# A change to a kernel

A Trainium2 kernel in raw Bass. Each change is traced through the code before it is run; then its result is given, and at the end why.

## The inputs

From the reference program:

~~~python
kernel_name = 'mk_seq_preln_d1_jaxref_r8_549cf1'
_drawn_inputs = setup_inputs
def setup_inputs(seed: int=0):
    np.random.seed(seed)
    _w = jnp.asarray
    def _L0_attn_setup():
        import jax, jax.numpy as jnp
        import numpy as np
        EPS = 1e-05
        HEADS = 16
        DIM_HEAD = 64
        SCALE = DIM_HEAD ** (-0.5)
        def _layernorm(x, g, b):
            mu = jnp.mean(x, axis=-1, keepdims=True)
            var = jnp.var(x, axis=-1, keepdims=True)
            return (x - mu) * jax.lax.rsqrt(var + EPS) * g + b
        key = jax.random.key(seed)
        ks = jax.random.split(key, 4)
        b, n, dim = (2, 256, 128)
        inner = HEADS * DIM_HEAD
        x = jax.random.normal(ks[0], (b, n, dim), dtype=jnp.float32)
        Wq = jax.random.normal(ks[1], (dim, inner), dtype=jnp.float32) * dim ** (-0.5)
        Wkv = jax.random.normal(ks[2], (dim, 2 * DIM_HEAD), dtype=jnp.float32) * dim ** (-0.5)
        Wo = jax.random.normal(ks[3], (inner, dim), dtype=jnp.float32) * inner ** (-0.5)
        return {'x': x, 'ln1_g': jnp.ones((dim,), jnp.float32), 'ln1_b': jnp.zeros((dim,), jnp.float32), 'Wq': Wq, 'Wkv': Wkv, 'Wo': Wo, 'ln2_g': jnp.ones((dim,), jnp.float32), 'ln2_b': jnp.zeros((dim,), jnp.float32)}
    _L0_attn_in = _L0_attn_setup()
    def _L0_ffn_setup():
        import jax, jax.numpy as jnp
        import numpy as np
        H = 128
        F = 512
        E = 8
        TOP_K = 2
        B, S = (1, 256)
        key = jax.random.key(seed)
        k0, k1, k2, k3 = jax.random.split(key, 4)
        hidden_states = jax.random.normal(k0, (B, S, H), dtype=jnp.float32)
        gate_w = jax.random.normal(k1, (E, H), dtype=jnp.float32) * 0.02
        gate_up_w = jax.random.normal(k2, (E, 2 * F, H), dtype=jnp.float32) * 0.02
        down_w = jax.random.normal(k3, (E, H, F), dtype=jnp.float32) * 0.02
        return {'hidden_states': hidden_states, 'gate_w': gate_w, 'gate_up_w': gate_up_w, 'down_w': down_w}
    _L0_ffn_in = _L0_ffn_setup()
    _d = {'L0_attn_x': _L0_attn_in['x'], 'L0_attn_ln1_g': _L0_attn_in['ln1_g'], 'L0_attn_ln1_b': _L0_attn_in['ln1_b'], 'L0_attn_Wq': _L0_attn_in['Wq'], 'L0_attn_Wkv': _L0_attn_in['Wkv'], 'L0_attn_Wo': _L0_attn_in['Wo'], 'L0_attn_ln2_g': _L0_attn_in['ln2_g'], 'L0_attn_ln2_b': _L0_attn_in['ln2_b'], 'L0_ffn_gate_w': _L0_ffn_in['gate_w'], 'L0_ffn_gate_up_w': _L0_ffn_in['gate_up_w'], 'L0_ffn_down_w': _L0_ffn_in['down_w']}
    _x0 = _d['L0_attn_x']
    _d['L0_attn_x'] = jax.random.normal(jax.random.fold_in(jax.random.key(seed), 1), (4, 512, 128), dtype=_x0.dtype)
    del _x0
    return _d
def setup_inputs(seed=0):
    import zlib
    import numpy as np
    out = dict(_drawn_inputs(seed))
    spreads = {'L0_attn_ln1_g': (1.0, 0.2),
     'L0_attn_ln1_b': (0.0, 0.1),
     'L0_attn_ln2_g': (1.0, 0.2),
     'L0_attn_ln2_b': (0.0, 0.1)}
    factors = {'L0_ffn_gate_w': 8.0, 'L0_ffn_gate_up_w': 8.0, 'L0_ffn_down_w': 8.0}
    for name, (base, spread) in spreads.items():
        noise = np.random.default_rng([zlib.crc32(name.encode()), seed]).standard_normal(out[name].shape)
        drawn = base * np.exp(spread * noise) if base else spread * noise
        out[name] = jnp.asarray(drawn.astype(out[name].dtype))
    for name, factor in factors.items():
        out[name] = (out[name] * factor).astype(out[name].dtype)
    return out
~~~

## The kernel

This version passes the check below. Parts that the changes do not touch are left out, as marked.

~~~python
from contextlib import ExitStack
import concourse.bass as bass
from concourse import mybir
F32 = mybir.dt.float32
F32R = mybir.dt.float32r
U32 = mybir.dt.uint32
ALU = mybir.AluOpType
ACT = mybir.ActivationFunctionType
AX_X = mybir.AxisListType.X
P = 128
HEADS = 16
DH = 64
EPS = 1e-5
UH = 8
UP = UH // 2
JT = 4
TOP_K = 2
# ... lines 18 to 22 left out
def attention_schedule(units):
# ... lines 24 to 27 left out
    for n, kind in enumerate(IN_STEPS):
        place(FIRST_V_AT if kind in ("V", "VC") else -1000 + n, 4, kind, 0, 0)
        for b in range(1, units // 2):
            place(2 * slots * (b - 1) + IN_AT[n] + (LATER if b == 1 else 0), 4, kind, b, 0)
    for b in range(units // 2 - 1):
        at, lag = (AFTER_AT, 2) if b < units // 2 - 2 else (LATE_AFTER_AT, 0.25)
        for n, kind in enumerate(AFTER_STEPS):
# ... lines 35 to 37 left out
    for pair in range(units * UP):
        u, p = divmod(pair, UP)
        at = (-30, -11, *FIRST_Q_AT)[pair] if pair < 4 else 8 * pair - 19 - lead
# ... lines 41 to 52 left out
    for u in range(units):
        after = slots * (u + 1)
# ... lines 55 to 62 left out
        else:
            for c, at in enumerate(LAST_SUM_AT):
                place(after + at, 6, "SUM", u, c)
# ... lines 66 to 71 left out
AFTER_AT = (29, 30, 33, 45, 51, 52, 54, 54, 55, 57, 58, 60, 61, 63, 65, 67, 69, 84, 88, 92, 95)
LATE_AFTER_AT = (29, 30, 33, 40, 45, 47, 48, 48, 49, 50, 52, 53, 54, 54.5, 55, 55, 56, 58, 59, 60, 61)
# ... lines 74 to 82 left out
FIRST_Q_AT = (-3, 3)
# ... lines 84 to 88 left out
BUSY = {"start": 20, "K": 8, "MAX": 5, "V": 3, "rows": 1}
# ... lines 90 to 92 left out
SLOT = P
ROW = P + 2
NOWHERE = 1 << 20
LIST_TILES = (9, 8)
FIRST_TILES = sum(LIST_TILES)
# ... lines 98 to 101 left out
AFTER_STEPS = ("YT", "YSTAT", "YADD", "XSTAT", "XNORM", "X3T", "LOGIT", "CHOOSE0", "CHOOSE1", "CHOOSE2",
               "CHOOSE3", "CHOOSE4", "CHOOSE5", "CHOOSE6", "CHOOSE7", "RANK", "PLACE", "LIST0", "LIST1", "LIST2", "LIST3")
def kernel_body(nc, x, ln1_g, ln1_b, wq, wkv, wo, ln2_g, ln2_b, gate_wT, gate_upT, downT,
                              eye, head_rows, sum_rows, low_parts, lower, out):
    NB, S, D = x.shape
    T = NB * S
    TPB = S // P
    E = gate_wT.shape[1]
    F = gate_upT.shape[2] // 2
    FC = F // P
    UNITS = NB * HEADS // UH
    PAIRS = HEADS // 2
    SCALE = float(DH) ** -0.5
    assert D == P and S == 4 * P and JT == TPB and UNITS == 2 * NB
    x_t = x.rearrange("b (p t) d -> b p t d", t=TPB)
    out_t = out.rearrange("b (p t) d -> b p t d", t=TPB)
    sorted_rows = nc.dram_tensor("sorted_rows", [(E + 1) * T, ROW], F32).ap()
    parts = nc.dram_tensor("parts", [TOP_K * T, P], F32).ap()
    NT = (TOP_K * T + E * (SLOT - 1)) // SLOT
    REST = NT - FIRST_TILES
    JS = T // SLOT
# ... lines 123 to 128 stand in the diff
    first_heads = [head for head, _ in shift_heads]
    last_unit = UNITS - 1
    with ExitStack() as whole:
        def sb(stack, name, shape, dt=F32):
            return stack.enter_context(nc.sbuf_tensor(name, shape, dt))
        def ps(stack, name, shape):
# ... lines 135 to 145 left out
        x1 = sb(whole, "x1", [P, NB * TPB, P])
        yT = sb(whole, "yT", [P, S])
# ... lines 148 to 150 left out
        xr = sb(whole, "xr", [P, TOP_K, TPB, ROW])
        ids = sb(whole, "ids", [P, NB, TOP_K, TPB], U32)
        before = sb(whole, "before", [P, P])
        ones = sb(whole, "ones", [P, P])
        bases = sb(whole, "bases", [P, E])
        steps_of = sb(whole, "steps_of", [P, E, JS])
        places = sb(whole, "places", [P, REST])
# ... lines 158 to 160 left out
        tri = sb(whole, "tri", [P, E, E])
# ... lines 162 to 164 left out
        cmp = sb(whole, "cmp", [P, TPB, E, E])
# ... lines 166 to 168 left out
        pick = sb(whole, "pick", [P, TOP_K, TPB, E])
        upto = sb(whole, "upto", [P, TPB + 1, E])
        rank = sb(whole, "rank", [P, TPB, E])
        of_pick = sb(whole, "of_pick", [P, TOP_K, TPB, E])
        share = sb(whole, "share", [P, TOP_K, TPB])
        place_f = sb(whole, "place_f", [P, TOP_K, TPB])
        place_i = sb(whole, "place_i", [P, TOP_K, TPB], U32)
        more = sb(whole, "more", [P, E])
        more_upto = sb(whole, "more_upto", [P, E])
# ... lines 178 to 188 stand in the diff
        sumsel = sb(whole, "sumsel", [P, 3, 32])
        headsel = sb(whole, "headsel", [P, UP, P], F32R)
        sums = sb(whole, "sums", [P, S])
        spread = sb(whole, "spread", [P, SPREAD])
        rinv = sb(whole, "rinv", [P, SPREAD])
        halves = sb(whole, "halves", [P, 2, SPREAD], F32R)
        rhl = sb(whole, "rhl", [P, S], F32R)
        raw = sb(whole, "raw", [P, RAW_SLOTS, S])
        ao = sb(whole, "ao", [P, 2, S])
        wof = sb(whole, "wof", [P, PAIRS, P])
        q_ps = ps(whole, "q_ps", [P, S])
        pv_ps = ps(whole, "pv_ps", [P, S])
        sum_ps = ps(whole, "sum_ps", [P, S])
        y_ps = ps(whole, "y_ps", [P, S])
        assert (NB - 1) % 2 == 1 and E == EXPERTS and S % SLOT == 0
        half_set = sem("half_set")
        idle_set = sem("idle_set")
        x1_in = [sem(f"x1_in{b}") for b in range(NB)]
# ... lines 207 to 233 left out
        tiles_ready = sem("tiles_ready")
        w_in = [sem(f"w_in{e}") for e in range(E)]
        down_mm = sem("down_mm")
        xs_in = [sem(f"xs_in{k}") for k in range(FIRST_TILES)] + [sem(f"xs_pair{n}") for n in range((REST + 1) // 2)]
        def tile_in(k):
            return k if k < FIRST_TILES else FIRST_TILES + (k - FIRST_TILES) // 2
        def tiles_with(k):
            return sum(tile_in(n) == tile_in(k) for n in range(NT))
        count = {"dve": 0, "pool": 0, "ln": 0, "ln_pool": 0, "ln_dve": 0}
        def link(dve, ins):
            ins.then_inc(dve_own, 1)
            count["dve"] += 1
            dve.wait_ge(dve_own, count["dve"])
        def link_pool(pool, ins):
            ins.then_inc(pool_own, 1)
            count["pool"] += 1
            pool.wait_ge(pool_own, count["pool"])
        norm_of = {"STAT0": xn_ready, "YSTAT": y_normed, "XSTAT": x3_ready}
        applied = [(norm_of[kind], b + 2 if kind == "STAT0" else b + 1) for kind, b, _ in
                   [*steps, *((kind, LB, 0) for kind in AFTER_STEPS)] if kind in norm_of]
        def ln_moments(dve, tile):
            if count["ln_dve"]:
                dve.wait_ge(ln_rstd, count["ln_dve"])
# ... lines 257 to 263 left out
        def ln_rsqrt(pool, twice=False):
            scale, add = (1.0 + EPS, EPS * EPS) if twice else (1.0, EPS)
            count["ln_pool"] += 1
            pool.wait_ge(ln_stats, count["ln_pool"])
            if count["ln_pool"] >= 2:
                pool.wait_ge(*applied[count["ln_pool"] - 2])
# ... lines 270 to 272 left out
            nc.gpsimd.tensor_tensor(offset[:, :], neg_mean[:, :], rstd[:, :], ALU.mult).then_inc(ln_rstd, 1)
        def ln_apply(act, dst, src, tiles=range(TPB)):
            count["ln"] += 1
            act.wait_ge(ln_rstd, count["ln"])
# ... lines 277 to 314 left out
        def after_scalar(act, kind, b, bank):
# ... lines 316 to 323 left out
            if kind == "XNORM":
                if b >= 1:
                    act.wait_ge(x3_turned, b)
                    act.wait_ge(x3_copied, b)
                    act.wait_ge(rows_sent, 16 * TOP_K * TPB * b)
                ln_apply(act, xr[:, 0, :, 0:P], x1[:, b * TPB:(b + 1) * TPB, :]).then_inc(x3_ready, 1)
            if kind == "X3T":
                act.wait_ge(x3_turned, b + 1)
                nc.scalar.activation(x3T[:, :], bank[:, :], ACT.Copy).then_inc(x3T_ready, 1)
# ... lines 333 to 337 left out
        def add_offset(pool, b):
            tiles = x1[:, b * TPB:(b + 1) * TPB, :]
            pool.wait_ge(xn_ready, b + 2)
            pool.wait_ge(consts2_in, 64)
            nc.gpsimd.tensor_tensor(tiles, tiles, b2[:, :].unsqueeze(1).broadcast_to([P, TPB, P]),
                                    ALU.add).then_inc(x1_offset, 1)
        def after_gpsimd(pool, kind, b):
            if kind in ("YSTAT", "XSTAT"):
                if b == LB:
                    count["ln_pool"] += 1
                    pool.wait_ge(ln_stats, count["ln_pool"])
# ... lines 349 to 351 left out
            if kind == "YADD" and b < LB:
                pool.wait_ge(y_normed, b + 1)
                pool.wait_ge(x1_offset, b + 1)
                tiles = x1[:, b * TPB:(b + 1) * TPB, :]
                link_pool(pool, nc.gpsimd.tensor_tensor(z[:, :, :], z[:, :, :],
                                                        g2[:, :].unsqueeze(1).broadcast_to([P, TPB, P]), ALU.mult))
                nc.gpsimd.tensor_tensor(tiles, tiles, z[:, :, :], ALU.add).then_inc(y_added, 1)
            if kind == "PLACE":
                if b == 0:
                    pool.wait_ge(rows_filled, 16 * FILLS)
                else:
                    pool.wait_ge(rows_sent, 16 * TOP_K * TPB * b)
# ... lines 364 to 372 left out
        def last_norms(dve, kind, tiles, bank):
            def moments_of(tile):
# ... lines 375 to 380 left out
                nc.vector.tensor_scalar(var_eps[:, :], moments[:, :, 1], EPS, None, ALU.add).then_inc(ln_stats, 1)
                count["ln_dve"] += 1
                link(dve, nc.vector.tensor_scalar(neg_mean[:, :], moments[:, :, 0], -1.0, None, ALU.mult))
            if kind == "YSTAT":
                dve.wait_ge(x3_ready, LB)
                dve.wait_ge(y_added, LB)
                dve.wait_ge(y_turned, NB)
# ... lines 388 to 393 left out
            if kind == "YADD":
                dve.wait_ge(z_ready, NB)
                dve.wait_ge(ln_rstd, count["ln_dve"])
                dve.wait_ge(x1_offset, NB)
# ... lines 398 to 403 left out
            if kind == "XNORM":
                dve.wait_ge(x3_turned, LB)
                dve.wait_ge(x3_copied, LB)
                dve.wait_ge(rows_sent, 16 * TOP_K * TPB * LB)
                dve.wait_ge(ln_rstd, count["ln_dve"])
# ... lines 409 to 412 left out
        def after_vector(dve, kind, b, bank):
            tiles = x1[:, b * TPB:(b + 1) * TPB, :]
            if b == LB:
                last_norms(dve, kind, tiles, bank)
# ... lines 417 to 419 left out
            elif kind == "XSTAT":
                dve.wait_ge(y_added, b + 1)
                ln_moments(dve, tiles)
            if kind == "CHOOSE0":
                logits = bank[:, 0:TPB * E].rearrange("p (t e) -> p t e", e=E)
                dve.wait_ge(logit_mm, b + 1)
                link(dve, nc.vector.tensor_reduce(most[:, :], logits, AX_X, ALU.max))
                nc.vector.tensor_tensor(pr[:, :, :], logits, most[:, :].unsqueeze(2).broadcast_to([P, TPB, E]),
                                        ALU.subtract).then_inc(logit_less, 1)
            if kind == "CHOOSE1":
                dve.wait_ge(prob_exp, b + 1)
                link(dve, nc.vector.tensor_reduce(most[:, :], pr[:, :, :], AX_X, ALU.add))
                link(dve, nc.vector.reciprocal(over[:, :], most[:, :]))
                link(dve, nc.vector.tensor_tensor(pr[:, :, :], pr[:, :, :],
                                                  over[:, :].unsqueeze(2).broadcast_to([P, TPB, E]), ALU.mult))
            if kind == "CHOOSE2":
                other = pr[:, :, :].unsqueeze(2).broadcast_to([P, TPB, E, E])
                this = pr[:, :, :].unsqueeze(3).broadcast_to([P, TPB, E, E])
                nc.vector.tensor_tensor(cmp[:, :, :, :], other, this, ALU.is_gt)
                link(dve, nc.vector.tensor_tensor(eqs[:, :, :, :], other, this, ALU.is_equal))
                link(dve, nc.vector.tensor_tensor(eqs[:, :, :, :], eqs[:, :, :, :],
                                                  tri[:, :, :].unsqueeze(1).broadcast_to([P, TPB, E, E]), ALU.mult))
            if kind == "CHOOSE3":
                link(dve, nc.vector.tensor_tensor(cmp[:, :, :, :], cmp[:, :, :, :], eqs[:, :, :, :], ALU.add))
                link(dve, nc.vector.tensor_reduce(cnt[:, :, :], cmp[:, :, :, :], AX_X, ALU.add))
            if kind == "CHOOSE4":
                if b >= 1:
                    dve.wait_ge(rank_mm, b)
                nc.vector.tensor_scalar(picked[:, :, :], cnt[:, :, :], TOP_K - 0.5, None, ALU.is_lt)
                for n in range(TOP_K):
                    last = nc.vector.tensor_scalar(pick[:, n, :, :], cnt[:, :, :], float(n), None, ALU.is_equal)
# ... lines 451 to 455 left out
                for t in range(TPB):
                    last = nc.vector.tensor_tensor(upto[:, t + 1, :], upto[:, t, :], picked[:, t, :], ALU.add)
# ... lines 458 to 460 left out
            if kind == "CHOOSE5":
                link(dve, nc.vector.tensor_tensor(of_pick[:, :, :, :], pick[:, :, :, :],
                                                  pr[:, :, :].unsqueeze(1).broadcast_to([P, TOP_K, TPB, E]), ALU.mult))
            if kind == "CHOOSE6":
                link(dve, nc.vector.tensor_reduce(share[:, :, :], of_pick[:, :, :, :], AX_X, ALU.add))
                link(dve, nc.vector.tensor_tensor(most[:, :], share[:, 0, :], share[:, 1, :], ALU.add))
            if kind == "CHOOSE7":
                link(dve, nc.vector.reciprocal(over[:, :], most[:, :]))
                nc.vector.tensor_tensor(xr[:, :, :, P], share[:, :, :],
                                        over[:, :].unsqueeze(1).broadcast_to([P, TOP_K, TPB]), ALU.mult)
            if kind == "PLACE":
                dve.wait_ge(rank_mm, b + 1)
                if b == 0:
                    dve.wait_ge(consts_set, 1)
                counted = nc.vector.tensor_tensor(rank[:, :, :], bank[:, 0:TPB * E].rearrange("p (t e) -> p t e", e=E),
                                                  bases[:, :].unsqueeze(1).broadcast_to([P, TPB, E]), ALU.add)
                if b >= LB - 2:
                    link(dve, counted)
                    counted = nc.vector.scalar_tensor_tensor(
# ... lines 480 to 485 stand in the diff
                                                  rank[:, :, :].unsqueeze(1).broadcast_to([P, TOP_K, TPB, E]),
# ... lines 487 to 498 stand in the diff
                if n:
                    link(dve, nc.vector.tensor_tensor(more[:, :], more[:, :], begun[:, 0:E], ALU.subtract))
# ... lines 501 to 537 stand in the diff
        def load_gate_up(sp, e):
            sp.dma_start(raw_w[:, e * 2 * F:(e + 1) * 2 * F], gate_upT[e]).then_inc(w_in[e], 16)
        def load_rows(sp, k, dst):
            at = sp.value_load(tile_at[0:1, 1, k:k + 1], min_val=0, max_val=(E + 1) * T - SLOT)
            sp.dma_start(dst, sorted_rows[bass.ds(at, SLOT), :]).then_inc(xs_in[tile_in(k)], 16)
        names = """wkv_in wq_in wo_in ones_set wkv_split wq_split headsel_set
# ... lines 544 to 557 left out
        def sums_done(eng, heads):
            eng.wait_ge(head_sum, sum(h < heads for h in gpsimd_heads))
            if any(h < heads for h in vector_heads):
                eng.wait_ge(vec_sum, sum(h < heads for h in vector_heads))
        def tail_vector(dve, kind, u, a):
            if kind == "RECIP":
# ... lines 564 to 568 left out
                nc.vector.tensor_tensor(halves[:, 1, :], rinv[:, :], halves[:, 0, :].bitcast(F32),
                                        ALU.subtract).then_inc(recip_done, 1)
            if kind == "NORM":
# ... lines 572 to 576 left out
                nc.vector.tensor_tensor(ao[:, k % 2, :], sum_ps[:, :], raw[:, k % RAW_SLOTS, :],
                                        ALU.mult).then_inc(ao_ready, 1)
        def tail_sync(sp, kind, u):
            if kind == "SPREAD":
# ... lines 581 to 583 left out
                for half in range(2):
                    sp.dma_start(spread[half * P // 2:(half + 1) * P // 2, :],
                                 sums[half:P:32, :]).then_inc(spread_in, 16)
# ... lines 587 to 595 left out
        def tail_scalar(act, kind, u, a):
            if kind == "SUMS":
# ... lines 598 to 600 left out
                nc.scalar.activation(sums[:, :], sum_ps[:, :], ACT.Copy).then_inc(sums_copied, 1)
# ... lines 602 to 607 left out
            if kind == "OUT" and (u * UP + a) % PAIRS == PAIRS - 1:
# ... lines 609 to 614 left out
                nc.scalar.activation(yT[:, :], y_ps[:, :], ACT.Copy).then_inc(y_ready, 1)
# ... lines 616 to 649 left out
        with ExitStack() as att:
# ... lines 651 to 681 left out
            def rows_came(eng, n):
                eng.wait_ge(mrow_in[n % 2], 16 * sum(heads // 2 for _, heads in shift_heads[n % 2:n + 1:2]))
# ... lines 684 to 687 left out
            def _(sp):
                sp.dma_start(x1[:, 0:TPB, :], x_t[0]).then_inc(x1_in[0], 16)
# ... lines 690 to 698 left out
                for half in range(2):
                    for part in range(2):
                        row = part * LOW_ROW + half * UH // 2
                        sp.dma_start(hs_raw[row:row + UH // 2, :, :],
                                     head_rows[half + 2 * part:P:32, :, :]).then_inc(hs_in, 16)
                for b in range(1, NB):
                    sp.dma_start(x1[:, b * TPB:(b + 1) * TPB, :], x_t[b]).then_inc(x1_in[b], 16)
# ... lines 706 to 708 left out
                for kind, u, a in steps:
                    tail_sync(sp, kind, u)
                    if kind == "SHIFT":
# ... lines 712 to 715 left out
                        for h in range(0, heads, 2):
                            slot = (head + h) % Q_SLOTS
                            first = (head % 4 + h) * JT
                            sp.dma_start(q_hm[DH:DH + 1, slot:slot + 2, :].bitcast(F32),
                                         mrow[first:first + 2 * JT, u % 2, :].bitcast(F32)).then_inc(mrow_in[u % 2], 16)
# ... lines 721 to 729 left out
                sp.wait_ge(tiles_ready, 1)
                sp.wait_ge(rows_sent, 16 * TOP_K * TPB * (LB - 1))
# ... lines 732 to 734 left out
            def _(pool):
# ... lines 736 to 738 left out
                def split(raw_ap, high, low, done):
                    link_pool(pool, nc.gpsimd.tensor_scalar(high, raw_ap, 1.0, 1.0, ALU.mult, ALU.mult))
                    nc.gpsimd.tensor_tensor(low, raw_ap, high.bitcast(F32), ALU.subtract).then_inc(done, 1)
# ... lines 742 to 756 left out
                for kind, u, a in steps:
# ... lines 758 to 767 left out
                    if kind == "Q":
# ... lines 769 to 771 left out
                        nc.gpsimd.tensor_scalar(q_hm[0:DH, slots, :], q_hl[0:DH, slots, :].bitcast(F32),
                                                1.0, 1.0, ALU.mult, ALU.mult).then_inc(q_top, 1)
                        if k == 0:
# ... lines 775 to 777 left out
                            for part in range(2):
                                held = slice(part * LOW_ROW, part * LOW_ROW + UH)
                                nc.gpsimd.tensor_scalar(headsel[held, :, :], hs_raw[held, :, :], 1.0, 1.0, ALU.mult,
                                                        ALU.mult).then_inc(headsel_set, 1)
                                pool.wait_ge(headsel_set, part + 1)
                            set_constants(pool)
                    if kind == "EXP" and a % JT == JT - 1:
                        head = u * UH + a // JT
                        if not vector_sums(head):
# ... lines 787 to 790 left out
                            nc.gpsimd.tensor_tensor(fold[:, :, :], prob[:, head % 4, 0:2, :],
                                                    prob[:, head % 4, 2:4, :], ALU.add).then_inc(prob_folded, 1)
# ... lines 793 to 795 left out
                            nc.gpsimd.tensor_tensor(psums[:, head % SUM_SLOTS, :], fold[:, 0, :], fold[:, 1, :],
                                                    ALU.add).then_inc(head_sum, 1)
                    if kind == "XL" and u >= 1:
                        pool.wait_ge(xh_ready, u + 1)
                        nc.gpsimd.tensor_tensor(xl[:, u % 2, :], xnT[:, :], xh[:, u % 2, :].bitcast(F32),
                                                ALU.subtract).then_inc(xl_ready, 1)
# ... lines 802 to 808 left out
            def _(dve):
                nc.vector.memset(kly[DH:DH + 1, :, :].bitcast(F32), 1.0).then_inc(ones_set, 1)
                link(dve, nc.vector.memset(less_max[:, :, :].bitcast(F32), 0.0))
                for kind, u, a in steps:
# ... lines 813 to 822 left out
                    if kind == "XT":
# ... lines 824 to 829 left out
                        nc.vector.tensor_scalar(xnT[:, :], q_ps[:, :], gcol[:, :], bcol[:, :], ALU.mult,
                                                ALU.add).then_inc(xnT_sb, 1)
                    if kind == "XL" and b == 0:
                        dve.wait_ge(xh_ready, 1)
                        nc.vector.tensor_tensor(xl[:, 0, :], xnT[:, :], xh[:, 0, :].bitcast(F32),
                                                ALU.subtract).then_inc(xl_ready, 1)
                    if kind == "KL":
                        dve.wait_ge(kh_ready, b + 1)
                        nc.vector.tensor_tensor(kly[0:DH, b % 2, :], k_bank(b)[0:DH, :],
                                                khh[0:DH, b % 2, :].bitcast(F32),
                                                ALU.subtract).then_inc(kl_ready, 1)
                    if kind == "QLO":
                        for hd in range(2):
                            h = 2 * (u * UP + a) + hd
                            dve.wait_ge(q_hi, h + 1)
                            nc.vector.tensor_tensor(q_hl[DH:P, h % Q_SLOTS, :], q_ps[DH * hd:DH * hd + DH, :],
                                                    q_hl[0:DH, h % Q_SLOTS, :].bitcast(F32),
                                                    ALU.subtract).then_inc(q_lo, 1)
# ... lines 848 to 934 left out
            def _(pe):
# ... lines 936 to 951 left out
                for kind, u, a in steps:
# ... lines 953 to 985 left out
                    if kind == "MAX":
# ... lines 987 to 990 left out
                        if 2 <= k < 12:
                            keep_busy(BUSY["rows"])
# ... lines 993 to 996 left out
                    if kind == "EXP":
# ... lines 998 to 1010 left out
                        keys = slice(jt * P, (jt + 1) * P)
# ... lines 1012 to 1032 left out
                    if (kind, u, a) == ("SUM", last_unit, 1):
                        pe.wait_ge(tiles_ready, 1)
# ... lines 1035 to 1039 left out
        with ExitStack() as moe:
# ... lines 1041 to 1044 left out
            EOW = 16
            xs_first = sb(moe, "xs_first", [P, FIRST_TILES - EARLY_ROWS, ROW])
# ... lines 1047 to 1051 left out
            ht = sb(moe, "ht", [P, 2, F])
            spare = sb(moe, "spare", [P, 1])
            xs_rest = psums[:, :, :].rearrange("p k c -> p (k c)")[:, 0:REST * ROW].rearrange("p (k c) -> p k c", c=ROW)
            eow = raw[:, :, :].rearrange("p k c -> p (k c)")[:, 0:EOW * P].rearrange("p (k c) -> p k c", c=P)
            part_in = raw_w[:, 0:NB * TOP_K * S].rearrange("p (b n t d) -> p b n t d", b=NB, n=TOP_K, t=TPB)
            gate_ps = ps(moe, "gate_ps", [P, 2, F])
# ... lines 1058 to 1064 stand in the diff
                    return xs_early[:, k, :]
                return xs_first[:, k - EARLY_ROWS, :] if k < FIRST_TILES else xs_rest[:, k - FIRST_TILES, :]
            names = """wh_ready wd_in xt_mm xeh_ready xel_ready gate_mm up_mm gelu_done ha_ready ht_mm ht_ready
                eow_ready out_ready out_sent wl_ready wl_pool""".split()
            (wh_ready, wd_in, xt_mm, xeh_ready, xel_ready, gate_mm, up_mm, gelu_done, ha_ready, ht_mm, ht_ready,
             eow_ready, out_ready, out_sent, wl_ready, wl_pool) = [sem(n) for n in names]
            parts_sent = [sem(f"parts_sent{n}") for n in range(EOW)]
            parts_in = [sem(f"parts_in{b}") for b in range(NB)]
            BETWEEN = {"YT": 3, "YSTAT": 3, "YADD": 4, "XSTAT": 4, "XNORM": 5, "X3T": 6, "LOGIT": 6, "CHOOSE0": 6, "CHOOSE1": 7,
                       "CHOOSE2": 7, "CHOOSE3": 8, "CHOOSE4": 8, "RANK": 9, "CHOOSE5": 9,
                       "CHOOSE6": 9, "CHOOSE7": 9, "PLACE": 9, "LIST0": 10, "LIST1": 11,
                       "LIST2": 11, "LIST3": 12}
            SEND_AT = 9
            ROW_SENDS = range(SEND_AT, SEND_AT + TOP_K * TPB * 2 // 3 + 1)
            assert SEND_AT >= BETWEEN["PLACE"] and EOW >= TOP_K * TPB + 4
# ... lines 1080 to 1082 left out
            def results_due(k):
                due = 0
                for turn in range(3, k + 1):
# ... lines 1086 to 1090 left out
                    due = min(due + step, turn - 2, NT)
                return due
            VECTOR_LOW = 3
            def low_gate_up(eng, e, done):
                eng.wait_ge(wh_ready, e + 1)
                cols = slice(e * GU, (e + 1) * GU)
                eng.tensor_tensor(wl[:, cols], raw_w[:, cols], wh[:, cols].bitcast(F32), ALU.subtract).then_inc(done, 1)
            def low_gate_up_pieces(pool, e):
                pool.wait_ge(wh_ready, e + 1)
                for n in range(2):
                    cols = slice(e * GU + n * F, e * GU + (n + 1) * F)
                    nc.gpsimd.tensor_tensor(wl[:, cols], raw_w[:, cols], wh[:, cols].bitcast(F32),
                                            ALU.subtract).then_inc(wl_pool, 1)
# ... lines 1104 to 1109 stand in the diff
                def load_down(e):
                    sp.dma_start(wd[:, e * DN:(e + 1) * DN].rearrange("p (c n) -> p c n", n=P),
                                 downT[e].rearrange("(c p) n -> p c n", p=P)).then_inc(wd_in, 16)
                tail_sync(sp, "SPREAD", last_unit)
                for k in range(EARLY_ROWS, LIST_TILES[0]):
                    if k == EARLY_ROWS + 1:
                        tail_sync(sp, "GATHER", last_unit)
                    if k - EARLY_ROWS < E // 2:
                        load_down(2 * (k - EARLY_ROWS))
                        load_down(2 * (k - EARLY_ROWS) + 1)
                    load_rows(sp, k, rows(k))
                for n, batches in ((1, NB - 1), (2, NB)):
                    first = sum(LIST_TILES[:n])
                    sp.wait_ge(tiles_ready, n + 1)
# ... lines 1124 to 1139 stand in the diff
                    pool.wait_ge(eow_ready, k + 1)
                    nc.gpsimd.indirect_dma_start(
                        out=parts, out_offset=bass.IndirectOffsetOnAxis(ap=rows(k)[:, P + 1:P + 2].bitcast(U32), axis=0),
                        in_=eow[:, k % EOW, :], in_offset=None, bounds_check=TOP_K * T - 1,
                        oob_is_err=False).then_inc(parts_sent[k % EOW], 16)
                for i in range(EARLY_SENDS, TOP_K * TPB):
# ... lines 1146 to 1149 left out
                for k in range(OPEN, NT + 3):
                    pool.wait_ge(eow_ready, k - 2)
                    for kind in between(k):
                        after_gpsimd(pool, kind, LB)
                    if k in ROW_SENDS:
                        for i in range((3 * (k - SEND_AT) + 1) // 2, min((3 * (k - SEND_AT) + 4) // 2, TOP_K * TPB)):
# ... lines 1156 to 1159 left out
            def _(dve):
                def x_low(k):
# ... lines 1162 to 1164 left out
                    nc.vector.tensor_tensor(xel[:, k % 2, :], xt_ps[:, :], xeh[:, k % 2, :].bitcast(F32),
                                            ALU.subtract).then_inc(xel_ready, 1)
                def hidden(k):
                    dve.wait_ge(gelu_done, k + 1)
                    dve.wait_ge(up_mm, k + 1)
                    if k >= 2:
                        dve.wait_ge(ht_mm, k - 1)
                    nc.vector.tensor_tensor(ha[:, k % 2, :], up_ps[:, k % 2, :], gl[:, k % 2, :],
                                            ALU.mult).then_inc(ha_ready, 1)
                def weigh(k):
# ... lines 1175 to 1182 stand in the diff
                low_gate_up(dve, 1, wl_ready)
                tail_vector(dve, "NORM", last_unit, 0)
                low_gate_up(dve, 2, wl_ready)
                tail_vector(dve, "NORM", last_unit, 1)
                hidden(1)
                tail_vector(dve, "NORM", last_unit, 2)
                tail_vector(dve, "NORM", last_unit, 3)
                hidden(2)
                for k in range(OPEN, NT + 3):
                    weigh(k - 3)
                    if RAW_TILES <= k + 1 < NT:
                        x_low(k + 1)
                    if k < NT:
# ... lines 1196 to 1206 stand in the diff
                    gate_up = slice(e * GU, (e + 1) * GU)
                    act.wait_ge(w_in[e], 16)
                    nc.scalar.activation(wh[:, gate_up], raw_w[:, gate_up], ACT.Copy).then_inc(wh_ready, 1)
                def x_high(k):
                    act.wait_ge(xt_mm, k + 1)
                    if k >= 2:
# ... lines 1213 to 1220 left out
                def take_turned(k):
# ... lines 1222 to 1224 left out
                    nc.scalar.activation(ht[:, k % 2, :], ht_ps[:, :], ACT.Copy).then_inc(ht_ready, 1)
# ... lines 1226 to 1245 left out
                for k in range(OPEN, NT + 3):
                    if k + 1 < NT:
                        x_high(k + 1)
                    if k < NT:
                        gelu(k)
                    if 0 <= k - 1 < NT:
# ... lines 1252 to 1257 stand in the diff
                    if k == 0:
                        pe.wait_ge(raw_ready, UNITS * UP)
                    elif k <= RAW_TILES:
                        pe.wait_ge(xeh_ready, k)
                    else:
                        pe.wait_ge(xel_ready, k - RAW_TILES)
                    pe.wait_ge(xs_in[tile_in(k)], 16 * tiles_with(k))
                    nc.tensor.transpose(xt_ps[:, :], rows(k)[:, 0:P], ident[:, :]).then_inc(xt_mm, 1)
                def weights(k, of_each, first, width):
                    return bass.ds(tile_expert[k] * of_each + first, width)
                def times(dst, k, first):
                    cols = weights(k, GU, first, F)
# ... lines 1270 to 1274 left out
                def turn_hidden(k):
                    pe.wait_ge(ha_ready, k + 1)
                    if k >= 1:
                        pe.wait_ge(ht_ready, k)
                    for c in range(FC):
                        part = slice(c * P, (c + 1) * P)
                        last = nc.tensor.transpose(ht_ps[:, part], ha[:, k % 2, part], ident[:, :])
                    last.then_inc(ht_mm, 1)
# ... lines 1283 to 1293 stand in the diff
                    if kind in ("X3T", "LOGIT", "RANK"):
                        pe.wait_ge(*after_bank_read({"X3T": "YT", "LOGIT": "X3T", "RANK": "LOGIT"}[kind], LB))
                    after_tensor(pe, kind, LB, bank)
                def gate(k):
                    if k < RAW_TILES:
                        pe.wait_ge(xeh_ready, k + 1)
# ... lines 1300 to 1338 left out
                for k in range(OPEN, NT + 2):
                    if k + 1 < NT:
                        turn_in(k + 1)
                    if k < NT:
                        if k in (LIST_TILES[0], FIRST_TILES):
                            pe.wait_ge(tiles_ready, 2 if k < FIRST_TILES else 3)
# ... lines 1345 to 1353 left out
                    if 0 <= k - 1 < NT:
# ... lines 1355 to 1370 left out
    for rest in (0, 2):
# ... lines 1372 to 1401 left out
~~~

## The check

Each version is built for the chip and then run in the instruction-level simulator with its race detector on. The run must end, and the outputs must be finite and agree with the reference within bounds. A version can fail by a data race, a semaphore race, a deadlock, NaN or inf, wrong values, a read of memory that it has not written, or a refusal by the build. The simulator fills memory that was never written with NaN and refuses most reads of bytes that still belong to an earlier tile. The race detector takes semaphore waits and drains, with what follows from them, as order. Queue order serves between TensorE's matmuls and transposes, except in the row-tile case below; on another engine it does not order a compute instruction's write after an earlier compute instruction's read, whatever the distance. It also counts as data races, when nothing orders them, two engines on one PSUM bank and 32-partition quadrant, reads included; two matmuls from different row tiles of one tiling mode into one bank and quadrant; and two Pool instructions in which different Q7 cores both read or both write the same 16 partitions, the cores being counted from each operand's start partition. A wait on an engine's compute instruction covers its earlier compute instructions. Most reads of SBUF or PSUM bytes last written under another tensor's name are refused, padding included.

## Change 1, to the kernel above

~~~diff
--- before.py
+++ after.py
@@ -123,6 +123,7 @@
     for count, batches in ((LIST_TILES[0], NB - 2), (FIRST_TILES, NB - 1)):
         assert count * SLOT < TOP_K * batches * S - E * (SLOT - 1) + SLOT
     LB = NB - 1
+    OLD_TILES = TOP_K * LB * S // SLOT + E - 1
     FILLS = (E + 1) * T // S
     steps = attention_schedule(UNITS)
     shift_heads = shifts(UNITS)
@@ -178,11 +179,17 @@
         begun = sb(whole, "begun", [P, E + 1])
         turned_from = sb(whole, "turned_from", [P, E])
         taken = sb(whole, "taken", [P, E])
-        passed = sb(whole, "passed", [P, REST, E])
+        passed = sb(whole, "passed", [P, REST, 2 * E])
         tile_e = sb(whole, "tile_e", [P, REST])
         tile_j = sb(whole, "tile_j", [P, REST])
         tile_at = sb(whole, "tile_at", [P, 2, NT], U32)
         steps_more = sb(whole, "steps_more", [P, E, JS])
+        steps_old = sb(whole, "steps_old", [P, E, JS])
+        lengths = sb(whole, "lengths", [P, 2 * E])
+        ends = sb(whole, "ends", [P, 2 * E])
+        starts = sb(whole, "starts", [P, 2 * E + 1])
+        jumps = sb(whole, "jumps", [P, 2 * E])
+        second = sb(whole, "second", [P, REST])
         raw_w = sb(whole, "raw_w", [P, E * 2 * F])
         xs_early = sb(whole, "xs_early", [P, EARLY_ROWS, ROW])
         psums = sb(whole, "psums", [P, SUM_SLOTS, S])
@@ -480,6 +487,12 @@
                         out=steps_more[:, :, :], in0=steps_of[:, :, :], scalar=float(SLOT - 1 if b < LB else 0),
                         in1=bank[:, TPB * E:(TPB + 1) * E].unsqueeze(2).broadcast_to([P, E, JS]), op0=ALU.add,
                         op1=ALU.is_lt)
+                if b == LB - 1:
+                    link(dve, counted)
+                    counted = nc.vector.scalar_tensor_tensor(
+                        out=steps_old[:, :, :], in0=steps_of[:, :, :], scalar=0.0,
+                        in1=bank[:, TPB * E:(TPB + 1) * E].unsqueeze(2).broadcast_to([P, E, JS]), op0=ALU.add,
+                        op1=ALU.is_lt)
                 counted.then_inc(rank_read, 1)
                 dve.wait_ge(rank_read, b + 1)
                 link(dve, nc.vector.tensor_tensor(of_pick[:, :, :, :], pick[:, :, :, :],
@@ -487,12 +500,13 @@
                                                   ALU.mult))
                 link(dve, nc.vector.tensor_reduce(place_f[:, :, :], of_pick[:, :, :, :], AX_X, ALU.add))
                 nc.vector.tensor_copy(place_i[:, :, :], place_f[:, :, :]).then_inc(place_ready, 1)
-            if kind in ("LIST0", "LIST1", "LIST2", "LIST3") and b >= LB - 2:
+            if kind in ("LIST0", "LIST1", "LIST2", "LIST3") and LB - 2 <= b < LB:
                 list_tiles(dve, kind, b - (LB - 2))
+            if kind in ("LIST0", "LIST1", "LIST2", "LIST3") and b == LB:
+                list_rest(dve, kind)
         def list_tiles(dve, kind, n):
             first = sum(LIST_TILES[:n])
-            rest = n == len(LIST_TILES)
-            count = REST if rest else LIST_TILES[n]
+            count = LIST_TILES[n]
             links = [P, count, E]
             if kind == "LIST0":
                 link(dve, nc.vector.tensor_reduce(more[:, :], steps_more[:, :, :], AX_X, ALU.add))
@@ -501,37 +515,70 @@
                 other = more[:, :].unsqueeze(1).broadcast_to([P, E, E])
                 link(dve, nc.vector.tensor_tensor(cmp[:, 0, :, :], other, tri[:, :, :], ALU.mult))
                 link(dve, nc.vector.tensor_reduce(more_upto[:, :], cmp[:, 0, :, :], AX_X, ALU.add))
-                if not rest:
-                    link(dve, nc.vector.tensor_scalar(taken[:, :], more_upto[:, :], -1.0, float(count), ALU.mult, ALU.add))
-                    link(dve, nc.vector.scalar_tensor_tensor(out=taken[:, :], in0=taken[:, :], scalar=0.0,
-                                                             in1=more[:, :], op0=ALU.max, op1=ALU.min))
+                link(dve, nc.vector.tensor_scalar(taken[:, :], more_upto[:, :], -1.0, float(count), ALU.mult, ALU.add))
+                link(dve, nc.vector.scalar_tensor_tensor(out=taken[:, :], in0=taken[:, :], scalar=0.0,
+                                                         in1=more[:, :], op0=ALU.max, op1=ALU.min))
                 link(dve, nc.vector.tensor_tensor(more_upto[:, :], more_upto[:, :], more[:, :], ALU.add))
             if kind == "LIST1":
-                link(dve, nc.vector.tensor_tensor(passed[:, 0:count, :], more_upto[:, :].unsqueeze(1).broadcast_to(links),
+                link(dve, nc.vector.tensor_tensor(passed[:, 0:count, 0:E], more_upto[:, :].unsqueeze(1).broadcast_to(links),
                                                   places[:, 0:count].unsqueeze(2).broadcast_to(links), ALU.is_le))
-                link(dve, nc.vector.tensor_reduce(tile_e[:, 0:count], passed[:, 0:count, :], AX_X, ALU.add))
+                link(dve, nc.vector.tensor_reduce(tile_e[:, 0:count], passed[:, 0:count, 0:E], AX_X, ALU.add))
                 if n:
                     link(dve, nc.vector.tensor_tensor(turned_from[:, :], begun[:, 1:E + 1], begun[:, 0:E], ALU.subtract))
                     link(dve, nc.vector.tensor_tensor(more[:, :], more[:, :], turned_from[:, :], ALU.subtract))
             if kind == "LIST2":
-                link(dve, nc.vector.tensor_tensor(passed[:, 0:count, :], passed[:, 0:count, :],
+                link(dve, nc.vector.tensor_tensor(passed[:, 0:count, 0:E], passed[:, 0:count, 0:E],
                                                   more[:, :].unsqueeze(1).broadcast_to(links), ALU.mult))
-                link(dve, nc.vector.tensor_reduce(tile_j[:, 0:count], passed[:, 0:count, :], AX_X, ALU.add))
+                link(dve, nc.vector.tensor_reduce(tile_j[:, 0:count], passed[:, 0:count, 0:E], AX_X, ALU.add))
                 link(dve, nc.vector.tensor_tensor(tile_j[:, 0:count], places[:, 0:count], tile_j[:, 0:count], ALU.subtract))
                 if n:
                     link(dve, nc.vector.tensor_tensor(tile_j[:, 0:count], tile_j[:, 0:count],
                                                       begun[:, 0:1].broadcast_to([P, count]), ALU.add))
-                if not rest:
-                    link(dve, nc.vector.tensor_tensor(begun[:, 0:E], begun[:, 0:E], taken[:, :], ALU.add))
+                link(dve, nc.vector.tensor_tensor(begun[:, 0:E], begun[:, 0:E], taken[:, :], ALU.add))
             if kind == "LIST3":
-                link(dve, nc.vector.tensor_scalar(tile_j[:, 0:count], tile_j[:, 0:count], float(JS - 1), float(SLOT), ALU.min,
-                                                  ALU.mult))
-                link(dve, nc.vector.scalar_tensor_tensor(out=tile_j[:, 0:count], in0=tile_e[:, 0:count], scalar=float(T),
-                                                         in1=tile_j[:, 0:count], op0=ALU.mult, op1=ALU.add))
-                link(dve, nc.vector.tensor_scalar(tile_e[:, 0:count], tile_e[:, 0:count], float(E - 1), None, ALU.min))
-                at = slice(first, first + count)
-                nc.vector.tensor_copy(tile_at[:, 0, at], tile_e[:, 0:count])
-                nc.vector.tensor_copy(tile_at[:, 1, at], tile_j[:, 0:count]).then_inc(tiles_ready, 1)
+                set_list(dve, first, count)
+        def set_list(dve, first, count):
+            link(dve, nc.vector.tensor_scalar(tile_j[:, 0:count], tile_j[:, 0:count], float(JS - 1), float(SLOT), ALU.min,
+                                              ALU.mult))
+            link(dve, nc.vector.scalar_tensor_tensor(out=tile_j[:, 0:count], in0=tile_e[:, 0:count], scalar=float(T),
+                                                     in1=tile_j[:, 0:count], op0=ALU.mult, op1=ALU.add))
+            link(dve, nc.vector.tensor_scalar(tile_e[:, 0:count], tile_e[:, 0:count], float(E - 1), None, ALU.min))
+            at = slice(first, first + count)
+            nc.vector.tensor_copy(tile_at[:, 0, at], tile_e[:, 0:count])
+            nc.vector.tensor_copy(tile_at[:, 1, at], tile_j[:, 0:count]).then_inc(tiles_ready, 1)
+        def list_rest(dve, kind):
+            links = [P, REST, 2 * E]
+            if kind == "LIST0":
+                link(dve, nc.vector.tensor_reduce(more[:, :], steps_more[:, :, :], AX_X, ALU.add))
+                link(dve, nc.vector.tensor_reduce(starts[:, E:2 * E], steps_old[:, :, :], AX_X, ALU.add))
+                link(dve, nc.vector.tensor_copy(starts[:, 0:E], begun[:, 0:E]))
+                link(dve, nc.vector.memset(starts[:, 2 * E:2 * E + 1], 0.0))
+                link(dve, nc.vector.tensor_tensor(lengths[:, 0:E], starts[:, E:2 * E], starts[:, 0:E], ALU.subtract))
+                link(dve, nc.vector.tensor_tensor(lengths[:, E:2 * E], more[:, :], starts[:, E:2 * E], ALU.subtract))
+                for n in range(2):
+                    other = lengths[:, n * E:(n + 1) * E].unsqueeze(1).broadcast_to([P, E, E])
+                    link(dve, nc.vector.tensor_tensor(cmp[:, n, :, :], other, tri[:, :, :], ALU.mult))
+                    link(dve, nc.vector.tensor_reduce(ends[:, n * E:(n + 1) * E], cmp[:, n, :, :], AX_X, ALU.add))
+                link(dve, nc.vector.tensor_tensor(ends[:, :], ends[:, :], lengths[:, :], ALU.add))
+                link(dve, nc.vector.tensor_tensor(ends[:, E:2 * E], ends[:, E:2 * E],
+                                                  ends[:, E - 1:E].broadcast_to([P, E]), ALU.add))
+            if kind == "LIST1":
+                link(dve, nc.vector.tensor_tensor(passed[:, :, :], ends[:, :].unsqueeze(1).broadcast_to(links),
+                                                  places[:, :].unsqueeze(2).broadcast_to(links), ALU.is_le))
+                link(dve, nc.vector.tensor_reduce(tile_e[:, :], passed[:, :, :], AX_X, ALU.add))
+                link(dve, nc.vector.tensor_tensor(jumps[:, :], starts[:, 1:2 * E + 1], starts[:, 0:2 * E], ALU.subtract))
+                link(dve, nc.vector.tensor_tensor(jumps[:, :], lengths[:, :], jumps[:, :], ALU.subtract))
+                link(dve, nc.vector.tensor_scalar(second[:, :], tile_e[:, :], float(E) - 0.5, float(-E), ALU.is_gt, ALU.mult))
+                link(dve, nc.vector.tensor_tensor(tile_e[:, :], tile_e[:, :], second[:, :], ALU.add))
+            if kind == "LIST2":
+                link(dve, nc.vector.tensor_tensor(passed[:, :, :], passed[:, :, :],
+                                                  jumps[:, :].unsqueeze(1).broadcast_to(links), ALU.mult))
+                link(dve, nc.vector.tensor_reduce(tile_j[:, :], passed[:, :, :], AX_X, ALU.add))
+                link(dve, nc.vector.tensor_tensor(tile_j[:, :], places[:, :], tile_j[:, :], ALU.subtract))
+                link(dve, nc.vector.tensor_tensor(tile_j[:, :], tile_j[:, :], starts[:, 0:1].broadcast_to([P, REST]),
+                                                  ALU.add))
+            if kind == "LIST3":
+                set_list(dve, FIRST_TILES, REST)
         tile_expert = []
         def load_expert(pe, k):
             tile_expert.append(pe.value_load(tile_at[0:1, 0, k:k + 1], min_val=0, max_val=E - 1))
@@ -1058,7 +1105,9 @@
             up_ps = ps(moe, "up_ps", [P, 2, F])
             ht_ps = q_ps
             xt_ps = pv_ps[:, 0:P]
-            down_ps = sum_ps[:, 0:P]
+            TWO_BANKS = 14
+            def down_ps(k):
+                return (y_ps if k >= TWO_BANKS and k % 2 else sum_ps)[:, 0:P]
             bank = y_ps
             def rows(k):
                 if k < EARLY_ROWS:
@@ -1104,6 +1153,13 @@
                     pool.wait_ge(wl_pool, 2 * (e - VECTOR_LOW) + n + 1)
             def sent(eng, k):
                 eng.wait_ge(parts_sent[k % EOW], 16 * (k // EOW + 1))
+            def load_part(eng, b, n):
+                eng.dma_start(part_in[:, b, n, :, :], parts[n * T + b * S:n * T + (b + 1) * S, :].rearrange(
+                    "(p t) d -> p t d", t=TPB)).then_inc(parts_in[b], 16)
+            def store_half(eng, half):
+                eng.wait_ge(out_ready, LB + half + 1)
+                t = slice(half * TPB // 2, (half + 1) * TPB // 2)
+                eng.dma_start(out_t[LB][:, t, :], x1[:, LB * TPB:NB * TPB, :][:, t, :]).then_inc(out_sent, 16)
             block2 = moe.enter_context(nc.Block())
             @block2.sync
             def _(sp):
@@ -1124,16 +1180,19 @@
                     sp.wait_ge(rows_sent, 16 * TOP_K * TPB * batches)
                     for k in range(first, first + LIST_TILES[n] if n == 1 else NT):
                         load_rows(sp, k, rows(k))
+                for k in range(OLD_TILES - EOW, OLD_TILES):
+                    sent(sp, k)
+                for b in range(LB):
+                    for n in range(TOP_K):
+                        load_part(sp, b, n)
+                for b in range(LB):
+                    sp.wait_ge(out_ready, b + 1)
+                    sp.dma_start(out_t[b], x1[:, b * TPB:(b + 1) * TPB, :]).then_inc(out_sent, 16)
                 for k in range(NT - EOW, NT):
                     sent(sp, k)
-                for b in range(NB):
-                    for n in range(TOP_K):
-                        sp.dma_start(part_in[:, b, n, :, :], parts[n * T + b * S:n * T + (b + 1) * S, :].rearrange(
-                            "(p t) d -> p t d", t=TPB)).then_inc(parts_in[b], 16)
-                for b in range(NB):
-                    sp.wait_ge(out_ready, b + 1)
-                    sp.dma_start(out_t[b], x1[:, b * TPB:(b + 1) * TPB, :]).then_inc(out_sent, 16)
-                sp.wait_ge(out_sent, 16 * NB)
+                load_part(sp, LB, 0)
+                store_half(sp, 0)
+                sp.wait_ge(out_sent, 16 * (LB + 2))
             @block2.gpsimd
             def _(pool):
                 def send(k):
@@ -1175,8 +1234,13 @@
                     dve.wait_ge(down_mm, k + 1)
                     if k >= EOW:
                         sent(dve, k - EOW)
-                    nc.vector.tensor_scalar(eow[:, k % EOW, :], down_ps[:, :], rows(k)[:, P:P + 1], None,
+                    nc.vector.tensor_scalar(eow[:, k % EOW, :], down_ps(k), rows(k)[:, P:P + 1], None,
                                             ALU.mult).then_inc(eow_ready, 1)
+                def add_parts(b, t):
+                    tiles = x1[:, b * TPB:(b + 1) * TPB, :][:, t, :]
+                    dve.wait_ge(parts_in[b], 32)
+                    link(dve, nc.vector.tensor_tensor(tiles, tiles, part_in[:, b, 0, t, :], ALU.add))
+                    nc.vector.tensor_tensor(tiles, tiles, part_in[:, b, 1, t, :], ALU.add).then_inc(out_ready, 1)
                 tail_vector(dve, "RECIP", last_unit, 0)
                 low_gate_up(dve, 0, wl_ready)
                 hidden(0)
@@ -1196,11 +1260,10 @@
                         hidden(k)
                     for kind in between(k):
                         after_vector(dve, kind, LB, bank)
-                for b in range(NB):
-                    tiles = x1[:, b * TPB:(b + 1) * TPB, :]
-                    dve.wait_ge(parts_in[b], 32)
-                    link(dve, nc.vector.tensor_tensor(tiles, tiles, part_in[:, b, 0, :, :], ALU.add))
-                    nc.vector.tensor_tensor(tiles, tiles, part_in[:, b, 1, :, :], ALU.add).then_inc(out_ready, 1)
+                    if NT - 2 <= k < NT - 2 + LB:
+                        add_parts(k - (NT - 2), slice(0, TPB))
+                for half in range(2):
+                    add_parts(LB, slice(half * TPB // 2, (half + 1) * TPB // 2))
             @block2.scalar
             def _(act):
                 def high_weights(e):
@@ -1252,6 +1315,10 @@
                         take_turned(k - 1)
                     for kind in between(k):
                         after_scalar(act, kind, LB, bank)
+                for k in range(NT - EOW, NT):
+                    sent(act, k)
+                load_part(act, LB, 1)
+                store_half(act, 1)
             @block2.tensor
             def _(pe):
                 def turn_in(k):
@@ -1283,11 +1350,11 @@
                 def down(k):
                     pe.wait_ge(ht_ready, k + 1)
                     if k >= 1:
-                        pe.wait_ge(eow_ready, k)
+                        pe.wait_ge(eow_ready, k - 1 if k >= TWO_BANKS else k)
                     else:
                         pe.wait_ge(ao_ready, UNITS * UP)
                     for c in range(FC):
-                        last = nc.tensor.matmul(down_ps[:, :], ht[:, k % 2, c * P:(c + 1) * P],
+                        last = nc.tensor.matmul(down_ps(k), ht[:, k % 2, c * P:(c + 1) * P],
                                                 wd[:, weights(k, DN, c * P, P)], start=c == 0, stop=c == FC - 1)
                     last.then_inc(down_mm, 1)
                 def between_step(kind):
~~~

### Trace

1. Hunks in order.
   - New constant `OLD_TILES`.
   - `passed` widens to `2 * E`. New SBUF tensors are `steps_old`, `lengths`, `ends`, `starts`, `jumps`, `second`.
   - `PLACE` at `b == LB - 1` fills `steps_old` from the PSUM bank.
   - The list at `b == LB` moves to `list_rest`; `list_tiles` loses its rest branch; `set_list` is factored out.
   - `down_ps` becomes a function over `sum_ps` and `y_ps`, with `TWO_BANKS = 14`.
   - Helpers `load_part` and `store_half`. Sync loads the old batches' parts early and stores half of the last batch.
   - Vector reads `down_ps(k)`, adds parts in turns from `NT - 2`, then adds two halves.
   - Scalar loads one part and stores one half.
   - `down(k)` waits `eow_ready` at `k - 1` instead of `k` once `k >= TWO_BANKS`.

2. Constants. x is (4, 512, 128), so NB=4, S=512, T=2048, E=8, LB=3. NT=(4096+1016)//128=39, FIRST_TILES=17, REST=22, JS=16. OLD_TILES=2*3*512//128+7=31. Three batches give 3072 rows, whose tiles number at most (3072+1016)//128=31, so the constant bounds the tiles holding old rows. SBUF growth per partition is 704 B for `passed`, 512 B for `steps_old`, and about 350 B for the rest, which is small.

3. `PLACE` at b=2. `link(dve, counted)` completes `steps_more`, then `steps_old` takes `j*128 < count`, the ceiling. `in0` is SBUF and `in1` is the single PSUM input, the form the neighbouring instruction already has. `rank_read` is raised once, by the last instruction, so the bank is released only after both reads. Closed.

4. `list_rest` arithmetic. Segment s runs 0 to 15, old segments first. `starts` holds begun for 0..7, ceil(old) for 8..15 and 0 at 16, so all 17 columns are written before `jumps` reads `starts[:, 1:17]`. For place p in segment s, the subtracted sum is the lengths before s minus (starts[s]-starts[0]). Adding starts[0] gives p - lengths + starts[s], as needed. Past the end, s=16: `second` is -8, tile_e=8, tile_j is at most 15*128, and the row is at most 16384+1920=18304, exactly the `max_val` (9*2048-128). Each producer is linked, `cmp[:, n]` with n up to 1 fits TPB=4, and `ends[:, E - 1:E]` does not overlap its output. Closed.

5. Does y_ps serve both the between steps and `down`? The first odd k from 14 is 15. The last bank reader printed is `PLACE` at turn 9. down(15) waits `eow_ready` 14, which is weigh(13), issued by Vector in turn 16 and therefore covering turn 9. Scalar's `X3T` copy at turn 6 precedes take_turned(15), which the `ht_ready` 16 wait covers. That reuse is ordered.

6. Bank by k, from `y_ps if k >= TWO_BANKS and k % 2 else sum_ps`:
   - k=12: sum_ps.
   - k=13: 13 >= 14 is false, so sum_ps.
   - k=14: even, so sum_ps.
   - k=15: y_ps. k=16: sum_ps. k=17: y_ps.

   Waits on `eow_ready` in `down`:
   - k=13 waits 13, so weigh(12) is done; sum_ps is free.
   - k=14 waits k-1=13, again weigh(12) only.
   - k=15 waits 14, weigh(13); y_ps is free.
   - k=16 waits 15, weigh(14), the last reader of sum_ps; free.
   - k=38 waits 37, weigh(36), the last reader of sum_ps; free.

   The steady state is sound. At k=14 the previous occupant of sum_ps is tile 13, whose reader is weigh(13), raising `eow_ready` to 14. The wait at 13 does not include it.

7. Does something else order weigh(13) before down(14)? Vector turn 16 issues weigh(13), then x_low(17) and hidden(16). Turn 15 holds weigh(12), x_low(16), hidden(15). The TensorE loop ends at turn NT+1 with hidden turning at k-1, so down(14) falls no later than turn 16.
   - turn_in(17) waits for `xel_ready` 17-RAW_TILES at most, which is x_low(16), Vector turn 15.
   - turn_hidden(15) waits `ha_ready` 16, hidden(15), Vector turn 15.
   - `ht_ready` 15 is take_turned(14), Scalar turn 15; it depends on ha_ready 15 through TensorE.
   - hidden(16) needs TensorE's up products of tile 16, and TensorE turns that tile's hidden rows only in turn 17.
   - x_low(17) needs turn_in(17), and its result is waited on by turn_in(18) and gate(17), in turn 17.

   None of the waits ahead of down(14) reaches weigh(13). Some TensorE loop lines are left out, but every printed wait fits this. Nothing shown carries an instruction at or after weigh(13) into down(14).

8. Consequence. TensorE's down(14), writing sum_ps columns 0:128 with `start=c == 0`, may run while Vector reads the same columns for tile 13. The Trainium skill's PSUM page says two engines on one bank and quadrant at once raise a collision, so a semaphore must separate them. Here the later matmul also overwrites the product before it is weighed.

9. Remaining places. Sync's `sent` for k=15..30 expects 16 for slot 15 and 32 for slots 0..14. Reuse of a slot is gated by Vector's own `sent(dve, k - EOW)`, so fills of one semaphore do not mix. Scatters of tiles 31..38 carry only last-batch rows or dummy rows, so their bytes differ from those that the early part loads read. `part_in` overlays raw_w, whose last weight readers precede the gates of far earlier tiles.

10. Counts at the end. Vector adds b=0,1,2 at turns 37,38,39 and raises `out_ready` to 3. The halves make 4 and 5, matching `LB + half + 1`. `parts_in[3]` gets 16 from Sync and 16 from Scalar, and 32 is awaited. `out_sent` gets 3+2 stores, 80, equal to `16 * (LB + 2)`. No cycle appears among these waits.

11. Weighing. The list arithmetic, the y_ps reuse and the output tail hold. The changeover tile does not: down(14) and weigh(13) share sum_ps with a wait one short, which a happens-before detector should report on any schedule. Wrong values could follow from the same overlap, but the race is met first. The forecast is a data race on PSUM.

Verdict before the run: it fails with a data race (chance of passing: 5 in 100).

### Result

The version failed with a data race.

~~~text
PsumBankConflict: PSUM bank conflict (core 0): PE WRITE(sum_ps) and the earlier DVE READ(sum_ps) both use PSUM bank 2, partitions 0-31, and nothing orders them: the earlier instruction is DVE instruction #793 and engine PE is only synchronized with DVE instructions through #792.
Prior Instruction I-6817 : DVE TensorScalarPtr wait:S[down_mm]>=14 out=[dt.float32@raw_set+1664:[[2560, 128], [1, 128]]] in=[dt.float32@sum_ps_set:[[512, 128], [1, 128]], dt.float32@xs_first_set+1558:[[1950, 128], [1, 1]]] op0=AluOpType.mult reverse0=False op1=AluOpType.bypass reverse1=False apply_transpose=False is_tensor_scalar_addr=False is_scalar_tensor_tensor=False is_tensor_tensor_scan=False negate_second_output=False  update:S[eow_ready]++1
Current Instruction I-8606 :  PE Matmult out=[dt.float32@sum_ps_set:[[512, 128], [1, 128]]] in=[dt.float32@wd_set:R[PE_tmp_8604][[4096, 128], [1, 128]], dt.float32@ht_set:[[1024, 128], [1, 128]]] start_tensor_calc=True stop_tensor_calc=False tile_size=(128, 128) tile_position=(0, 0) 
~~~

## Trying a fix

Step 6 found it: PE instruction I-8606 is down(14) writing `sum_ps`, and DVE #793 is weigh(13), which waits for `down_mm` 14. PE is synchronized only through #792. The repair can make tile 14 await `eow_ready` 14; every later tile already covers its own bank's reader.

~~~diff
--- before.py
+++ after.py
@@ -1351,5 +1351,5 @@
                     pe.wait_ge(ht_ready, k + 1)
                     if k >= 1:
-                        pe.wait_ge(eow_ready, k - 1 if k >= TWO_BANKS else k)
+                        pe.wait_ge(eow_ready, k - 1 if k > TWO_BANKS else k)
                     else:
                         pe.wait_ge(ao_ready, UNITS * UP)
~~~

Tile 14 now waits for weigh(13), as it did before the change, while tiles 15 to 38 keep the relaxed wait and alternate banks. No cycle arises, since weigh(13) needs only down(13) and older scatters. The remaining risk is a fault hidden behind the first: the early reads of `parts` beside later scatters, or a list that places an old row too late. The counts and list bounds seem to hold, so a pass is likely. Chance of passing: 86 in 100.

The patched version passed the check.

The run confirms that one wait cures the race in the simulator; the patched version was not run on a chip. It adds no more order than needed: `down(14)` gives up its overlap with `weigh(13)`, and later tiles keep theirs. The forecast's "needs only down(13) and older scatters" is inexact: `if k >= EOW` spares tile 13 any scatter wait, and Vector's earlier queued work also precedes it.

## Why change 1 failed

The deciding rule, from the check and the Trainium skill's PSUM page, is that two engines on one bank and quadrant need a semaphore between them. A wait one tile late is safe only when the previous tile used another bank or quadrant, or when something else orders its reader first. Before the change, `down(k)` waited for `eow_ready` at k for each tile after the first, which protected the single bank. A chip is exposed too: overlap raises `PSUM_COLLISION` with wrong reads.

The trace in hindsight. The forecast was right. Step 6 decided it, by tabulating bank and wait for the tiles around the switch; step 7 then searched for another order and found none.

Step 7's turn for `down(14)` and its list of TensorE waits rest partly on left-out loop lines. The message settles that doubt for the missing order. Step 9's remark on the last `raw_w` weight readers also leans on left-out lines. The patched version keeps the list arithmetic, the `y_ps` reuse and the early part loads unchanged, and the check raised nothing against them.

To carry over. When a kernel switches from one PSUM bank to two part-way through a loop and relaxes the reuse wait by one, tabulate bank and awaited value for the tiles on both sides of the switch. The first tile of the new scheme may still share its predecessor's bank.
